# Attention with geometric penalties, then a mixture of routed and shared experts

A Trainium2 kernel in raw Bass, and a series of changes to it. Each change is traced through the code, then its result is given.

The kernel takes two batches of 2048 tokens through attention and then through sixteen routed and two shared experts. Each compute engine has its own instruction block and follows the same `run` schedule: batch 0's `inputs` and `attention`, then 72 expert steps per batch, with batch 1's `inputs` and `attention` placed among batch 0's steps. Attention covers 16 rows in 40 chunks of up to 512 columns. The scalar engine writes `row` (three slots) and `dx` (two halves), Pool subtracts `dx` from `row`, the vector engine turns `row` into a penalty on the scores, and the tensor engine works in eight PSUM banks. Counting semaphores order the engines against each other, and `Chain.settle` orders an engine's own dependent instructions.

## The inputs

The reference program's inputs, by name, type and shape:

~~~text
L0_attn_hidden_states: float32 [2, 2048, 128]
L0_attn_Wq: float32 [128, 128]
L0_attn_bq: float32 [128]
L0_attn_Wk: float32 [128, 128]
L0_attn_bk: float32 [128]
L0_attn_Wv: float32 [128, 128]
L0_attn_bv: float32 [128]
L0_attn_Wo: float32 [128, 128]
L0_attn_bo: float32 [128]
L0_attn_Wtq: float32 [2, 128]
L0_attn_btq: float32 [2]
L0_attn_Wfq: float32 [128, 2]
L0_attn_bfq: float32 [128]
L0_ffn_router_w: float32 [16, 128]
L0_ffn_bias: float32 [16]
L0_ffn_gate_w: float32 [16, 128, 128]
L0_ffn_up_w: float32 [16, 128, 128]
L0_ffn_down_w: float32 [16, 128, 128]
L0_ffn_sh_gate_w: float32 [128, 256]
L0_ffn_sh_up_w: float32 [128, 256]
L0_ffn_sh_down_w: float32 [256, 128]
L0_c: float32 [2, 128]
L0_wmod: float32 [128, 768]
~~~

## The kernel

This version passes the check below. Parts that the changes do not touch are left out, as marked.

~~~python
from contextlib import ExitStack
import numpy as np
import concourse.bass as bass
from concourse import mybir
F32 = mybir.dt.float32
BF16 = mybir.dt.bfloat16
F16 = mybir.dt.float16
U32 = mybir.dt.uint32
ALU = mybir.AluOpType
ACT = mybir.ActivationFunctionType
X = mybir.AxisListType.X
P = 128
NB = 2
N = 2048
BLK = N // P
W = 512
CH = N // W
PER = W // P
E = 16
NS = 2
EX = E + NS
GRP = 4
EPG = E // GRP
TOP = 4
SCALE = 2.5
EPS = 1e-5
NEAR = 0.25
WEDGE = 2.4417243e-4
HUGE = float(2.0 ** 90)
HUGER = float(2.0 ** 110)
FEAT = 27
TINY = 1e-30
QK_UP = 16.0
H_UP = 32.0
W_UP = 64.0
G_UP = 32.0
ROWS = 3
PIECE = EX // 2
STEPS = EX * CH
PIECES = 13
PIECE_EVERY = 2
VALUES_AT = ((7, 8), (11, 12))
CHUNKS_ROW = [i // PER + 1 for i in range(BLK)]
CHUNKS_BEFORE = [sum(CHUNKS_ROW[:i]) for i in range(BLK + 1)]
NCH = CHUNKS_BEFORE[BLK]
CHUNKS = [(i, c) for i in range(BLK) for c in range(CHUNKS_ROW[i])]
EXP_AT = {CHUNKS_BEFORE[i + 1]: i for i in range(BLK)}
TURN_AT = {n + CHUNKS_ROW[i] + 1: n for n, (i, c) in enumerate(CHUNKS)}
RISE_AT = {CHUNKS_BEFORE[i - 2] + CHUNKS_ROW[i - 3]: i for i in range(ROWS, BLK)}
MEASURES_AT = {0: [2]}
for slot, i in RISE_AT.items():
    for c in range(CHUNKS_ROW[i]):
        MEASURES_AT.setdefault(slot + c, []).append(CHUNKS_BEFORE[i] + c)
PRODUCT_AT = {slot + 1: n for slot, n in TURN_AT.items()}
FINISH_AT = {slot: CHUNKS[n][0] for slot, n in PRODUCT_AT.items() if CHUNKS[n][1] == CHUNKS_ROW[CHUNKS[n][0]] - 1}
SLOTS = max(PRODUCT_AT) + 1
ROOT_AT = {slot: i // PER for slot, i in FINISH_AT.items() if i % PER == PER - 1}
NORM_AT = {slot + 1: g for slot, g in ROOT_AT.items() if g < CH - 1}
SHIFT_AT = {slot + 1: g for slot, g in NORM_AT.items()}
SPLIT_AT = {slot + 1: g for slot, g in SHIFT_AT.items()}
BASE_AT = {9: 2, 20: 3}
WEIGHTS_AT = {12: 0, 17: 1, 25: 2, 30: 3, 35: 4, 40: 5}
ROOTS = 3 + CH
EARLY = (0, (CH - 1) * PER)
LAST = ((CH - 1) * PER, BLK)
ROUTE_PARTS = 6
LOGITS_AT = max(SPLIT_AT) + 1
ROUTE_AT = {LOGITS_AT + 1 + n: n for n in range(ROUTE_PARTS)}
HALVES = ((0, 6), (6, 12))
COMB_AT = {LOGITS_AT + 1 + ROUTE_PARTS + n: n for n in range(len(HALVES))}
LATE_STEPS = 8
class Chain:
    def __init__(self, engine, semaphore):
        self.engine, self.semaphore, self.n = engine, semaphore, 0
    def step(self, instruction):
        instruction.then_inc(self.semaphore, 1)
        self.n += 1
    def settle(self):
        self.engine.wait_ge(self.semaphore, self.n)
def build(nc, hs, Wq, bq, Wk, bk, Wv, bv, Wo, bo, Wtq, btq, Wfq, bfq, router_w, router_b,
          gate_w, up_w, down_w, sh_gate_w, sh_up_w, sh_down_w, cvec, wmod, out):
    ctx = ExitStack()
    with ctx:
        def sb(name, shape, dt=F32):
            return ctx.enter_context(nc.sbuf_tensor(name, shape, dt))
        def sem(name):
            return ctx.enter_context(nc.semaphore(name))
        bank = [ctx.enter_context(nc.psum_tensor(f"bank{i}", [P, W], F32)) for i in range(8)]
# ... lines 89 to 199 left out
        SMALL = 16
        def batch_view(t):
            return t.rearrange("b (n p) d -> p (b n) d", p=P)
        def run(inputs, attention, step, late):
            for k in range(PIECES):
                inputs(0, k)
            for n in range(SLOTS):
                attention(0, n)
            for s in range(NB * STEPS + 3):
                step(s)
                b, t = divmod(s, STEPS)
                if b < NB and t < LATE_STEPS:
                    late(b, t)
                if b + 1 < NB:
                    n = t - PIECE_EVERY * PIECES
                    if n < 0 and t % PIECE_EVERY == 0:
                        inputs(b + 1, t // PIECE_EVERY)
                    if 0 <= n < SLOTS:
                        attention(b + 1, n)
        def ring(b, which, n):
            first, second = ((0, 3), (1, 4), (2, 5), (7, 6))[which]
            return bank[second if b == 0 and n % 2 else first]
        def norm_bank(which, g):
            if which == 0:
                return bank[g % 2]
            return bank[7 if g == CH - 1 else 2]
        def value_bank(b, g):
            return bank[g % 2 + (3 if b == 0 else 0)]
        def turned_features(n):
            return (frT, flT)[n // 2][:, (n % 2) * 8 * P:(n % 2 + 1) * 8 * P]
        FEAT_BANK = (2, 0, 1, 2)
        def behind(b):
            return 2 if b == 0 else 1
        def smooth(s):
            return s < (NB - 1) * STEPS
        def ends_chunk(s, lag):
            return s >= lag and (s - lag) % EX == EX - 1
        @block.sync
        def _(sp):
# ... lines 239 to 241 left out
            for dst, src in ((wq, Wq), (wk, Wk), (wv, Wv), (wo, Wo), (rw, router_w), (wtq, Wtq), (wfq, Wfq)):
                sp.dma_start(dst[:, :], src).then_inc(small_loaded, 16)
            for n, src in enumerate((bq, bk, bv, bo, bfq)):
                sp.dma_start(cols[:, n:n + 1], src.rearrange("(d o) -> d o", o=1)).then_inc(small_loaded, 16)
            sp.dma_start(btq_bc[:, :], btq.rearrange("(o d) -> o d", o=1).broadcast_to([P, 2])).then_inc(small_loaded, 16)
            sp.dma_start(rb_bc[:, :], router_b.rearrange("(o d) -> o d", o=1).broadcast_to([P, E])).then_inc(small_loaded, 16)
            sp.wait_ge(x_loaded, 16)
            sp.dma_start(x[:, BLK:, :], batch_view(hs)[:, BLK:NB * BLK, :]).then_inc(x_loaded, 16)
# ... lines 250 to 268 left out
        def _(pool):
# ... lines 270 to 296 left out
            for k in range(3):
                chain.settle()
                chain.step(pool.affine_select(out=selw[:, :, :], in_=selw[:, :, :], compare_op=ALU.not_equal,
                                              fill=G_UP / (H_UP * W_UP) ** 2 / 2, base=-E * k, pattern=[[-1, E], [0, P]],
                                              channel_multiplier=1))
            chain.step(pool.affine_select(out=tri[:, :, :], in_=tri[:, :, :], compare_op=ALU.is_ge, fill=1.0,
                                          base=0, pattern=[[-1, GRP], [1, GRP]], channel_multiplier=0))
            chain.step(pool.memset(selx[0:3, :], HUGE))
            chain.step(pool.affine_select(out=sely[:, :], in_=sely[:, :], compare_op=ALU.is_ge, fill=0.0,
                                          base=-(FEAT - 3), pattern=[[0, P]], channel_multiplier=1))
            chain.step(pool.tensor_copy(iota[:, :], iotai[:, :]))
            chain.step(pool.memset(fr[:, :, 18:21], 1.0))
            chain.step(pool.memset(fl[:, :, 21:24], HUGE))
            chain.settle()
            pool.sem_inc(consts_ready, 1)
            def power(dst, src, exponent, count):
                pool.wait_ge(root_asked, count)
                pool.tensor_tensor(dst, src, exponent, ALU.pow).then_inc(root_ready, 1)
            def split(n):
                pool.wait_ge(stage_loaded[n % 2], (n // 2 + 1) * (16, 32)[n % 2])
                w, dst = stage[:, n % 2, :, :], (wg, wu, wd)[n // 2]
                lot = slice(n % 2 * PIECE, (n % 2 + 1) * PIECE)
                chain.step(pool.tensor_scalar(w, w, W_UP, None, ALU.mult)); chain.settle()
                chain.step(pool.tensor_copy(dst[:, 0, lot, :], w)); chain.settle()
                pool.tensor_tensor(dst[:, 1, lot, :], w, dst[:, 0, lot, :], ALU.subtract).then_inc(stage_used, 1)
            def base(b, g):
                if g == 0:
                    pool.wait_ge(set_dve, 4)
                    pool.wait_ge(unit_ready, b + 1)
                    pool.wait_ge(norm_ready, 2 * BLK * b + BLK)
                blocks = range(g * PER, (g + 1) * PER)
                own = x[:, b * BLK + g * PER:b * BLK + (g + 1) * PER, :]
                for k, i in enumerate(blocks):
                    chain.step(pool.tensor_scalar(share[:, k, :], own[:, k, :], mv[:, i, 0:1], rs[:, i:i + 1],
                                                  ALU.subtract, ALU.mult))
                chain.settle()
                for n, op in ((3, ALU.mult), (2, ALU.add)):
                    chain.step(pool.tensor_tensor(share[:, :, :], share[:, :, :],
                                                  terms[:, b, n:n + 1, :].broadcast_to([P, PER, P]), op))
                    chain.settle()
                for n in range(2):
                    chain.step(pool.tensor_tensor(own, own, share[:, :, :], ALU.add)); chain.settle()
                    for k, i in enumerate(blocks):
                        chain.step(pool.tensor_scalar(share[:, k, :], terms[:, b, n, :], unit[:, i, n:n + 1], None,
                                                      ALU.mult))
                    chain.settle()
                pool.tensor_tensor(own, own, share[:, :, :], ALU.add).then_inc(base_ready, 1)
                pool.wait_ge(base_ready, CH * b + g + 1)
            def measure(b, m):
                i, c = CHUNKS[m]
                w = min(W, (i + 1) * P - c * W)
                pool.wait_ge(dx_ready, NCH * b + m + 1)
                o = row[:, i % ROWS, c * W:c * W + w]
                pool.tensor_tensor(o, o, dx[:, m % 2, 0:w], ALU.subtract).then_inc(measure_ready, 1)
            def inputs(b, k):
                if k == 0:
                    power(rs[:, :], ve[:, :], minus_half[:, :], ROOTS * b + 1)
                if k == 5:
                    power(runit[:, :], nrm[:, :], minus_half[:, :], ROOTS * b + 2)
                if k == 7:
                    power(sdv[:, :], var[:, :], half[:, :], ROOTS * b + 3)
                if k in (8, 9):
                    base(b, k - 8)
                if k == PIECES - 1:
                    for m in range(2):
                        measure(b, m)
            def attention(b, n):
                for m in MEASURES_AT.get(n, ()):
                    measure(b, m)
                if n in ROOT_AT:
                    lot = slice(ROOT_AT[n] * PER, (ROOT_AT[n] + 1) * PER)
                    power(rs[:, lot], ve[:, lot], minus_half[:, lot], ROOTS * b + 4 + ROOT_AT[n])
                if n in BASE_AT:
                    base(b, BASE_AT[n])
                if b == 0 and n in WEIGHTS_AT:
                    split(WEIGHTS_AT[n])
            def step(s):
                if s < NB * STEPS:
                    pool.wait_ge(act_high, s + 1)
                    if s >= 3:
                        pool.wait_ge(down_made, s - 2)
                    pool.tensor_tensor(gp[:, s % 3, 1, :], act_g[:, s % 2, :], gp[:, s % 3, 0, :], ALU.subtract)\
                        .then_inc(act_split, 1)
            def late(b, t):
                pass
            run(inputs, attention, step, late)
        @block.scalar
        def _(act):
# ... lines 385 to 387 left out
            def shift(b, which, g):
                act.wait_ge(norm_turned, 2 * CH * b + which * CH + g + 1)
                src = norm_bank(which, g)
                act.activation(hT[:, g * W:(g + 1) * W], src[:, :], ACT.Identity,
                               bias=md[:, 3 * which, b:b + 1], scale=md[:, 3 * which + 1, b:b + 1])\
                   .then_inc(h_ready, 1)
            def rise(b, i):
                if i >= ROWS:
                    act.wait_ge(probs_turned, NCH * b + CHUNKS_BEFORE[i - ROWS + 1])
                L = (i + 1) * P
                act.activation(row[:, i % ROWS, 0:L], yb[:, 0:L], ACT.Abs, bias=nyi[:, i:i + 1])\
                   .then_inc(rise_ready, 1)
            def offsets(b, m):
                i, c = CHUNKS[m]
                w = min(W, (i + 1) * P - c * W)
                if m >= 2:
                    act.wait_ge(measure_ready, NCH * b + m - 1)
                act.wait_ge(rise_ready, BLK * b + i + 1)
                act.activation(dx[:, m % 2, 0:w], xb[:, c * W:c * W + w], ACT.Identity, bias=nxi[:, i:i + 1])\
                   .then_inc(dx_ready, 1)
            def mixture_input(b, g):
                shift(b, 1, g)
                act.wait_ge(h_ready, 2 * CH * b + CH + g + 1)
                if b:
                    act.wait_ge(up_made, STEPS * (b - 1) + EX * (g + 1))
                lot = slice(g * W, (g + 1) * W)
                act.mul(h2[:, 0, lot], hT[:, lot], H_UP).then_inc(mix_high, 1)
            def inputs(b, k):
                if 1 <= k <= CH:
                    shift(b, 0, k - 1)
                elif 5 <= k <= 8:
                    for m in (2 * (k - 5), 2 * (k - 5) + 1):
                        act.wait_ge(q_made, 2 * CH * b + m + 1)
                        act.activation((qT, kT)[m // CH][:, 0, m % CH * W:(m % CH + 1) * W], bank[m % 2][:, :],
                                       ACT.Identity, bias=colu[:, m // CH:m // CH + 1]).then_inc(high_ready, 1)
                if k in VALUES_AT[b]:
                    for g in (2 * VALUES_AT[b].index(k), 2 * VALUES_AT[b].index(k) + 1):
                        act.wait_ge(v_made, CH * b + g + 1)
                        act.copy(v[:, g * PER:(g + 1) * PER, :], value_bank(b, g)[:, :]).then_inc(v_ready, 1)
                if k == 9:
                    for n in (0, 2):
                        act.wait_ge(feat_turned, 4 * b + n + 1)
                        act.copy(turned_features(n), bank[FEAT_BANK[n]][0:FEAT, :].bitcast(BF16))\
                           .then_inc(feat_copied[0], 1)
                if k == 10:
                    for g in range(CH):
                        act.wait_ge(spread_made[1], CH * b + g + 1)
                        act.copy(yb[:, g * W:(g + 1) * W], bank[g % 2][:, :]).then_inc(spread_ready[1], 1)
                if k == PIECES - 1:
                    for m in range(2):
                        act.wait_ge(spread_ready[m], CH * (b + 1))
                    for i in range(ROWS):
                        rise(b, i)
                    for m in range(2):
                        offsets(b, m)
            def attention(b, n):
                if n in TURN_AT:
                    m = TURN_AT[n]
                    i, g = CHUNKS[m]
                    w = min(W, (i + 1) * P - g * W)
                    act.wait_ge(probs_turned, NCH * b + m + 1)
                    if m >= 2:
                        act.wait_ge(turned_used, NCH * b + m - 1)
                    act.copy(ptr[:, m % 2, 0:w], ring(b, 2, m)[:, 0:w]).then_inc(turned_copied, 1)
                if n in EXP_AT:
                    i = EXP_AT[n]
                    L = (i + 1) * P
                    act.wait_ge(max_ready, BLK * b + i + 1)
                    act.activation(row[:, i % ROWS, 0:L], row[:, i % ROWS, 0:L], ACT.Exp, bias=nmx[:, i:i + 1],
                                   accum_out=rsum[:, i:i + 1]).then_inc(probs_ready, 1)
                if n in RISE_AT:
                    rise(b, RISE_AT[n])
                for m in MEASURES_AT.get(n, ()):
                    offsets(b, m)
                if n in SHIFT_AT:
                    mixture_input(b, SHIFT_AT[n])
                if n == LOGITS_AT:
                    sigmoid(b, EARLY, bank[2], 0)
            def sigmoid(b, lot, src, n):
                act.wait_ge(logits_made, 2 * b + n + 1)
                act.activation(sig[:, lot[0]:lot[1], :], src[:, 0:(lot[1] - lot[0]) * E], ACT.Tanh,
                               scale=0.5 / (H_UP * W_UP)).then_inc(sig_ready, 1)
            def late(b, t):
                if t == 1:
                    mixture_input(b, CH - 1)
                if t == 3:
                    sigmoid(b, LAST, bank[7], 1)
            def step(s):
                if s < NB * STEPS:
                    act.wait_ge(gate_made, s + 1)
                    if s >= 2:
                        act.wait_ge(act_ready, s - 1)
                    func, half_of = (ACT.Tanh, 0.5) if smooth(s) else (ACT.Silu, 1.0)
                    act.activation(sg[:, s % 2, :], bank[3][:, :], func, scale=half_of / (H_UP * W_UP))\
                       .then_inc(silu_ready, 1)
                if 1 <= s <= NB * STEPS:
                    act.wait_ge(act_ready, s)
                    if s >= 4:
                        act.wait_ge(down_made, s - 3)
                    act.copy(gp[:, (s - 1) % 3, 0, :], act_g[:, (s - 1) % 2, :]).then_inc(act_high, 1)
                if ends_chunk(s, 2):
                    f = (s - 2) // EX
                    act.wait_ge(down_made, EX * (f + 1))
                    if f:
                        act.wait_ge(out_ready, f)
                    act.mul(ysb[:, :], bank[6][:, :], 1 / (G_UP * W_UP)).then_inc(y_copied, 1)
            run(inputs, attention, step, late)
        @block.tensor
        def _(pe):
# ... lines 497 to 515 left out
            mm(bank[4][:, 0:P], wv[:, :], wT[:, 2, :], start=True, stop=True)
            mm(bank[4][:, P:P + 1], wT[:, 2, :], cols[:, 2:3], start=True, stop=True).then_inc(set_pe, 1)
            def pair(out_bank, weights, data, start=True, stop=True):
                mm(out_bank, weights[0], data[0], start=start, stop=False)
                mm(out_bank, weights[0], data[1], start=False, stop=False)
                return mm(out_bank, weights[1], data[0], start=False, stop=stop)
            def turn_norm(b, which, g):
                if which == 0 and g >= 2:
                    pe.wait_ge(h_ready, 2 * CH * b + g - 1)
                pe.wait_ge(norm_ready, 2 * BLK * b + which * BLK + (g + 1) * PER)
                dst = norm_bank(which, g)
                for k in range(PER):
                    last = pe.transpose(dst[:, k * P:(k + 1) * P], xn[:, g % 2 * PER + k, :], ident[:, :])
                last.then_inc(norm_turned, 1)
            def inputs(b, k):
# ... lines 531 to 539 left out
                if k == 6:
                    pe.wait_ge(part_ready, 2 * b + 1)
                    mm(bank[2][:, 0:2], ones[:, :], part[:, :], start=True, stop=True).then_inc(part_summed, 1)
                if k == 7:
                    pe.wait_ge(part_ready, 2 * b + 2)
                    mm(bank[2][:, 0:5], ones[:, :], mpart[:, :], start=True, stop=True).then_inc(part_summed, 1)
                if 5 <= k <= 8:
                    for m in (2 * (k - 5), 2 * (k - 5) + 1):
                        if m >= 2:
                            pe.wait_ge(q_ready, 2 * CH * b + m - 1)
                        mm(bank[m % 2][:, :], wT[:, m // CH, :], hT[:, m % CH * W:(m % CH + 1) * W],
                           start=True, stop=True).then_inc(q_made, 1)
                if k == 6 and b == 0:
                    pe.wait_ge(set_dve, 3)
# ... lines 554 to 579 left out
                if k == 10:
                    for m in range(2):
                        pe.wait_ge(feat_copied[m], 2 * (b + 1))
                    for g in range(CH):
                        lot = frT[:, g * W:(g + 1) * W]
                        if g >= 2:
                            pe.wait_ge(spread_ready[1], CH * b + g - 1)
                        mm(bank[g % 2][:, :], sely[:, :], lot, start=True, stop=True).then_inc(spread_made[1], 1)
                        if g:
                            pe.wait_ge(spread_ready[0], CH * b + g)
                        mm(bank[2][:, :], selx[:, :], lot, start=True, stop=True).then_inc(spread_made[0], 1)
            def attention(b, n):
                lag = behind(b)
# ... lines 593 to 596 left out
                if n < NCH:
                    i, c = CHUNKS[n]
                    w = min(W, (i + 1) * P - c * W)
                    if n >= lag:
                        pe.wait_ge(dist_used, NCH * b + n - lag + 1)
                    d = ring(b, 1, n)
                    diag = c == CHUNKS_ROW[i] - 1
# ... lines 604 to 607 left out
                    if n >= lag:
                        pe.wait_ge(scores_masked, NCH * b + n - lag + 1)
                    pair(ring(b, 0, n)[:, 0:w], [qT[:, h, i * P:(i + 1) * P] for h in range(2)],
                         [kT[:, h, c * W:c * W + w] for h in range(2)]).then_inc(scores_made, 1)
                if n in TURN_AT:
# ... lines 613 to 615 left out
                    if m >= lag:
                        pe.wait_ge(turned_copied, NCH * b + m - lag + 1)
                    norms, combs = sum(at < n for at in SHIFT_AT), sum(at < n for at in COMB_AT)
                    if norms:
# ... lines 620 to 629 left out
                if n in PRODUCT_AT:
                    m = PRODUCT_AT[n]
                    i, g = CHUNKS[m]
                    pe.wait_ge(turned_copied, NCH * b + m + 1)
                    if i == 0 and b:
                        pe.wait_ge(comb_copied, 3 * b)
# ... lines 636 to 642 left out
                if n in SHIFT_AT or n == LOGITS_AT or n in COMB_AT:
                    turned = sum(at <= n for at in TURN_AT)
                    pe.wait_ge(turned_copied, NCH * b + turned)
                if n in SHIFT_AT:
                    turn_norm(b, 1, SHIFT_AT[n])
# ... lines 648 to 655 left out
            def logits(b, lot, dst):
                pe.wait_ge(mix_split, CH * b + lot[1] // PER)
                for i in range(*lot):
                    last = pair(dst[:, (i - lot[0]) * E:(i - lot[0] + 1) * E],
                                [h2[:, h, i * P:(i + 1) * P] for h in range(2)], [rT[:, h, :] for h in range(2)])
                last.then_inc(logits_made, 1)
            def turn_weights(lot, dst):
                for i in range(*lot):
                    last = pe.transpose(dst[0:3 * E, :].bitcast(BF16)[:, (i - lot[0]) * P:(i - lot[0] + 1) * P],
                                        cpart[:, i, :, :], identb[:, :])
                last.then_inc(comb_turned, 1)
            def late(b, t):
                if t == 1:
                    pe.wait_ge(row_ready, BLK * (b + 1))
                    turn_norm(b, 1, CH - 1)
                if t == 3:
                    logits(b, LAST, bank[7])
                if t == LATE_STEPS - 1:
                    pe.wait_ge(comb_ready, 2 * (b + 1))
                    turn_weights(LAST, bank[7])
            def step(s):
                b, e, c = s // STEPS, s % EX, s // EX % CH
                data = [h2[:, h, c * W:(c + 1) * W] for h in range(2)]
                if s == 0:
                    pe.wait_ge(scores_masked, NCH)
                    pe.wait_ge(turned_copied, NCH)
                    pe.wait_ge(row_ready, BLK)
                    pe.wait_ge(stage_used, 6)
                if s < NB * STEPS:
                    if e == 0 and c in (0, CH - 1):
                        pe.wait_ge(mix_split, CH * b + (CH if c else CH - 1))
                        pe.wait_ge(comb_copied, 3 * b + (3 if c else 2))
                    if s:
                        pe.wait_ge(hidden_ready if smooth(s - 1) else silu_ready, s)
                    pair(bank[3][:, :], [wg[:, h, e, :] for h in range(2)], data).then_inc(gate_made, 1)
                    if e < E:
                        if E * (s // EX) + e:
                            pe.wait_ge(silu_weighted, E * (s // EX) + e)
                        mm(bank[5][:, :], selw[:, e, :], combT[:, c * W:(c + 1) * W], start=True, stop=True)\
                            .then_inc(weight_made, 1)
                def up():
                    if s:
                        pe.wait_ge(act_ready, s)
                    pair(bank[4][:, :], [wu[:, h, e, :] for h in range(2)], data).then_inc(up_made, 1)
                if ends_chunk(s, 3):
                    f = (s - 3) // EX
                    pe.wait_ge(y_copied, f + 1)
                    for k in range(PER):
                        last = pe.transpose(bank[6][:, k * P:(k + 1) * P], ysb[:, k * P:(k + 1) * P], ident[:, :])
                    last.then_inc(y_turned, 1)
                    if s < NB * STEPS:
                        up()
                if 2 <= s < NB * STEPS + 2:
                    d = s - 2
                    pe.wait_ge(act_split, d + 1)
                    if d % EX == 0 and d:
                        pe.wait_ge(out_scaled, d // EX)
                    pair(bank[6][:, :], [wd[:, h, d % EX, :] for h in range(2)],
                         [gp[:, d % 3, h, :] for h in range(2)], start=(d % EX == 0), stop=(d % EX == EX - 1))\
                        .then_inc(down_made, 1)
                if s < NB * STEPS and not ends_chunk(s, 3):
                    up()
            run(inputs, attention, step, late)
        @block.vector
        def _(dve):
            chain = Chain(dve, dve_step)
            step, settle = chain.step, chain.settle
            def ask_root(lot):
                settle()
                dve.tensor_scalar(ve[:, lot], mv[:, lot, 1], EPS, None, ALU.add).then_inc(root_asked, 1)
            def input_stats(b):
                dve.wait_ge(x_loaded, 16 * (b + 1))
                for i in range(BLK):
                    step(dve.bn_stats(st[:, i, :], x[:, b * BLK + i, :]))
                settle()
                for i in range(BLK):
                    step(dve.bn_aggr(mv[:, i, :], st[:, i, :]))
                ask_root(slice(0, BLK))
# ... lines 734 to 795 left out
            def stats(b, i):
                step(dve.bn_stats(st[:, i, :], x[:, b * BLK + i, :])); settle()
                step(dve.bn_aggr(mv[:, i, :], st[:, i, :]))
            def layer_norm(b, which, g):
                if g >= 2 or which or b:
                    dve.wait_ge(norm_turned, 2 * CH * b + which * CH + g - 1)
                for k in range(PER):
                    i = g * PER + k
                    dve.tensor_scalar(xn[:, g % 2 * PER + k, :], x[:, b * BLK + i, :], mv[:, i, 0:1], rs[:, i:i + 1],
                                      ALU.subtract, ALU.mult).then_inc(norm_ready, 1)
            def inputs(b, k):
                if k == 0:
# ... lines 808 to 813 left out
                if k == 5:
# ... lines 815 to 824 left out
                    step(dve.tensor_tensor(nrm[:, :], sq[:, :, 0], sq[:, :, 1], ALU.add)); settle()
                    dve.tensor_scalar(nrm[:, :], nrm[:, :], 1e-24, None, ALU.max).then_inc(root_asked, 1)
                if k == 6:
                    dve.wait_ge(part_summed, 2 * b + 1)
# ... lines 829 to 839 left out
                if k == 7:
                    dve.wait_ge(root_ready, ROOTS * b + 2)
                    if b:
                        dve.wait_ge(base_ready, CH * b)
                    dve.tensor_tensor(unit[:, :, :], qp[:, :, :], runit[:, :].unsqueeze(2).broadcast_to([P, BLK, 2]),
                                      ALU.mult).then_inc(unit_ready, 1)
                    dve.wait_ge(part_summed, 2 * b + 2)
                    step(dve.tensor_copy(msum[:, :], bank[2][:, 0:5])); settle()
                    step(dve.tensor_tensor(m2[:, 0:4], msum[:, 0:4], msum[:, 0:4], ALU.mult))
                    step(dve.tensor_copy(m2[:, 4:5], msum[:, 4:5])); settle()
                    step(dve.tensor_tensor(m2[:, :], m2[:, :], vw[:, :], ALU.mult)); settle()
                    step(dve.tensor_reduce(var[:, :], m2[:, :], X, ALU.add)); settle()
                    dve.tensor_scalar(var[:, :], var[:, :], TINY, None, ALU.max).then_inc(root_asked, 1)
                    step(dve.tensor_copy(quant[:, :, 0:2], qc[:, :, :]))
                    step(dve.tensor_scalar(quant[:, :, 2], qc[:, :, 1], 1.0 / WEDGE, None, ALU.mult))
                    step(dve.tensor_scalar(quant[:, :, 3], mom[:, 3, :], -1.0, None, ALU.mult))
                    settle()
                    step(dve.tensor_scalar(nxi[:, :], quant[:, :, 0], -HUGE, None, ALU.mult))
                    step(dve.tensor_scalar(nyi[:, :], quant[:, :, 2], -HUGE, None, ALU.mult))
                if k == 8:
                    dve.wait_ge(root_ready, ROOTS * b + 3)
                    step(dve.tensor_scalar(sdv[:, :], sdv[:, :], 1.25, None, ALU.mult)); settle()
                    step(dve.scalar_tensor_tensor(out=thr[:, :], in0=msum[:, 3:4], scalar=2.0 / N, in1=sdv[:, :],
                                                  op0=ALU.mult, op1=ALU.add))
                    settle()
                    step(dve.tensor_scalar(quant[:, :, 4], quant[:, :, 3], thr[:, 0:1], None, ALU.add)); settle()
                    step(dve.tensor_copy(parts[:, 0, :, :], quant[:, :, :])); settle()
                    step(dve.tensor_tensor(rest[:, :, :], quant[:, :, :], parts[:, 0, :, :], ALU.subtract)); settle()
                    step(dve.tensor_copy(parts[:, 1, :, :], rest[:, :, :])); settle()
                    step(dve.tensor_tensor(rest[:, :, :], rest[:, :, :], parts[:, 1, :, :], ALU.subtract)); settle()
                    step(dve.tensor_copy(parts[:, 2, :, :], rest[:, :, :])); settle()
                    def by_part(a):
                        return parts[:, :, :, a].rearrange("p s i -> p i s")
                    for a in range(2):
                        o = 9 * a
                        step(dve.tensor_scalar(fl[:, :, o:o + 9].rearrange("p i (s t) -> p i s t", t=3),
                                               by_part(a).unsqueeze(3).broadcast_to([P, BLK, 3, 3]),
                                               2 * HUGE, None, ALU.mult))
                        step(dve.tensor_copy(fr[:, :, o:o + 9].rearrange("p i (s t) -> p i s t", s=3),
                                             by_part(a).unsqueeze(2).broadcast_to([P, BLK, 3, 3])))
                    step(dve.tensor_scalar(fl[:, :, 18:21], by_part(4), HUGE, None, ALU.mult))
                    step(dve.tensor_copy(fr[:, :, 21:24], by_part(3)))
                    step(dve.tensor_copy(fr[:, :, 24:27], by_part(2)))
                    settle()
                    dve.sem_inc(feat_ready, 1)
                if k == 7 and b == 0:
                    spread_terms()
                if 6 <= k <= 9:
                    for m in (2 * (k - 6), 2 * (k - 6) + 1):
                        q, n, lot = (qT, kT)[m // CH], m // CH, slice(m % CH * W, (m % CH + 1) * W)
                        dve.wait_ge(high_ready, 2 * CH * b + m + 1)
                        dve.scalar_tensor_tensor(out=q[:, 1, lot], in0=bank[m % 2][:, :], scalar=colu[:, n:n + 1],
                                                 in1=q[:, 0, lot], op0=ALU.add, op1=ALU.subtract)\
                           .then_inc(q_ready, 1)
                if k == 9:
                    for n in (1, 3):
                        dve.wait_ge(feat_turned, 4 * b + n + 1)
                        dve.tensor_copy(turned_features(n), bank[FEAT_BANK[n]][0:FEAT, :].bitcast(BF16))\
                           .then_inc(feat_copied[1], 1)
                if k == 10:
                    for g in range(CH):
                        dve.wait_ge(spread_made[0], CH * b + g + 1)
                        dve.tensor_copy(xb[:, g * W:(g + 1) * W], bank[2][:, :])\
                           .then_inc(spread_ready[0], 1)
            def split_input(b, g):
                lot = slice(g * W, (g + 1) * W)
                dve.wait_ge(mix_high, CH * b + g + 1)
                dve.scalar_tensor_tensor(out=h2[:, 1, lot], in0=hT[:, lot], scalar=H_UP, in1=h2[:, 0, lot],
                                         op0=ALU.mult, op1=ALU.subtract).then_inc(mix_split, 1)
            def attention(b, n):
                if n < NCH:
                    i, c = CHUNKS[n]
                    L = (i + 1) * P
                    o = row[:, i % ROWS, :]
                    dve.wait_ge(measure_ready, NCH * b + n + 1)
                    w = min(W, L - c * W)
                    dve.wait_ge(dist_made, NCH * b + n + 1)
                    dve.scalar_tensor_tensor(out=pen[:, n % 2, 0:w], in0=ring(b, 1, n)[:, 0:w], scalar=0.0,
                                             in1=o[:, c * W:c * W + w], op0=ALU.min, op1=ALU.min)\
                       .then_inc(dist_used, 1)
                    dve.wait_ge(dist_used, NCH * b + n + 1)
                    dve.wait_ge(scores_made, NCH * b + n + 1)
                    dve.tensor_tensor_reduce(o[:, c * W:c * W + w], ring(b, 0, n)[:, 0:w], pen[:, n % 2, 0:w],
                                             float(P) ** -0.5 / QK_UP ** 2, -3.0e38, ALU.add, ALU.max,
                                             mx[:, i, c:c + 1]).then_inc(scores_masked, 1)
                    if c == CHUNKS_ROW[i] - 1:
                        dve.wait_ge(scores_masked, NCH * b + n + 1)
                        dve.tensor_reduce(nmx[:, i:i + 1], mx[:, i, 0:c + 1], X, ALU.max, negate=True)\
                           .then_inc(max_ready, 1)
                if n in FINISH_AT:
                    i = FINISH_AT[n]
                    dve.wait_ge(probs_ready, BLK * b + i + 1)
                    step(dve.reciprocal(rinv[:, i:i + 1], rsum[:, i:i + 1])); settle()
                    dve.wait_ge(turned_used, NCH * b + CHUNKS_BEFORE[i + 1])
                    dve.wait_ge(base_ready, CH * b + i // PER + 1)
                    own = x[:, b * BLK + i, :]
                    dve.scalar_tensor_tensor(out=own, in0=ring(b, 3, i)[:, 0:P], scalar=rinv[:, i:i + 1],
                                             in1=own, op0=ALU.mult, op1=ALU.add).then_inc(row_ready, 1)
                    dve.wait_ge(row_ready, BLK * b + i + 1)
                    stats(b, i)
                if n in ROOT_AT:
                    ask_root(slice(ROOT_AT[n] * PER, (ROOT_AT[n] + 1) * PER))
                if n in NORM_AT:
                    dve.wait_ge(root_ready, ROOTS * b + 4 + NORM_AT[n])
                    layer_norm(b, 1, NORM_AT[n])
                if n in SPLIT_AT:
                    split_input(b, SPLIT_AT[n])
                if n in ROUTE_AT:
                    routing(b, EARLY, ROUTE_AT[n])
                if n in COMB_AT:
                    copy_weights(b, HALVES[COMB_AT[n]], COMB_AT[n], bank[2])
            def late(b, t):
                if t == 0:
                    dve.wait_ge(root_ready, ROOTS * (b + 1))
                    layer_norm(b, 1, CH - 1)
                if t == 2:
                    split_input(b, CH - 1)
                if 4 <= t < 4 + ROUTE_PARTS // 2:
                    for part_of in (2 * (t - 4), 2 * (t - 4) + 1):
                        routing(b, LAST, part_of)
                if t == LATE_STEPS - 1:
                    copy_weights(b, LAST, 2, bank[7])
            def copy_weights(b, lot, n, src):
                dve.wait_ge(comb_turned, 3 * b + n + 1)
                if b:
                    dve.wait_ge(weight_made, E * (CH * (b - 1) + lot[1] // PER))
                dve.tensor_copy(combT[:, lot[0] * P:lot[1] * P],
                                src[0:3 * E, :].bitcast(BF16)[:, 0:(lot[1] - lot[0]) * P]).then_inc(comb_copied, 1)
            def routing(b, lot, part_of):
                cut = slice(*lot)
                count = lot[1] - lot[0]
# ... lines 971 to 974 left out
                if part_of == 0:
                    dve.wait_ge(sig_ready, 2 * b + (1 if lot == EARLY else 2))
                    step(dve.tensor_scalar(sig_, sig_, 1.0, 0.5, ALU.add, ALU.mult)); settle()
                    step(dve.tensor_tensor(score_, sig_, rb_bc[:, :].unsqueeze(1).broadcast_to([P, count, E]), ALU.add))
# ... lines 979 to 1077 left out
_INS = ["L0_attn_hidden_states", "L0_attn_Wq", "L0_attn_bq", "L0_attn_Wk", "L0_attn_bk", "L0_attn_Wv",
# ... lines 1079 to 1081 left out
def kernel(**inputs):
# ... lines 1083 to 1086 left out
    for name in _INS:
        a = np.ascontiguousarray(inputs[name])
        arrays[f"in_{name}"] = a
        args.append(nc.dram_tensor(f"in_{name}", a.shape, mybir.dt.from_np(a.dtype), kind="ExternalInput").ap())
    args.append(nc.dram_tensor("out_x", (NB, N, P), F32, kind="ExternalOutput").ap())
# ... lines 1092 to 1095 left out
~~~

## The check

Each version is built for the chip and then run in the instruction-level simulator with its race detector on. The run must end, and the outputs must be finite and agree with the reference within bounds. A version can fail by a data race (a PSUM bank conflict among them), a semaphore race, a deadlock, NaN or inf, wrong values, a read of memory that it has not written, or a refusal by the build. The simulator fills memory that was never written with NaN and refuses most reads of bytes that still belong to an earlier tile.

## Change 1, to the kernel above

~~~diff
--- before.py
+++ after.py
@@ -58,8 +58,8 @@
 NORM_AT = {slot + 1: g for slot, g in ROOT_AT.items() if g < CH - 1}
 SHIFT_AT = {slot + 1: g for slot, g in NORM_AT.items()}
 SPLIT_AT = {slot + 1: g for slot, g in SHIFT_AT.items()}
-BASE_AT = {9: 2, 20: 3}
-WEIGHTS_AT = {12: 0, 17: 1, 25: 2, 30: 3, 35: 4, 40: 5}
+BASE_AT = {first + n: (g, n) for g, first in ((1, 0), (2, 10), (3, 22)) for n in range(4)}
+WEIGHTS_AT = {6: 0, 7: 1, 16: 2, 19: 3, 29: 4, 34: 5}
 ROOTS = 3 + CH
 EARLY = (0, (CH - 1) * PER)
 LAST = ((CH - 1) * PER, BLK)
@@ -219,6 +219,8 @@
         def ring(b, which, n):
             first, second = ((0, 3), (1, 4), (2, 5), (7, 6))[which]
             return bank[second if b == 0 and n % 2 else first]
+        def by_pool(b):
+            return b > 0
         def norm_bank(which, g):
             if which == 0:
                 return bank[g % 2]
@@ -319,23 +321,30 @@
                 chain.step(pool.tensor_scalar(w, w, W_UP, None, ALU.mult)); chain.settle()
                 chain.step(pool.tensor_copy(dst[:, 0, lot, :], w)); chain.settle()
                 pool.tensor_tensor(dst[:, 1, lot, :], w, dst[:, 0, lot, :], ALU.subtract).then_inc(stage_used, 1)
-            def base(b, g):
-                if g == 0:
+            def base(b, g, part_of):
+                if g == 0 and part_of == 0:
                     pool.wait_ge(set_dve, 4)
                     pool.wait_ge(unit_ready, b + 1)
                     pool.wait_ge(norm_ready, 2 * BLK * b + BLK)
                 blocks = range(g * PER, (g + 1) * PER)
                 own = x[:, b * BLK + g * PER:b * BLK + (g + 1) * PER, :]
-                for k, i in enumerate(blocks):
-                    chain.step(pool.tensor_scalar(share[:, k, :], own[:, k, :], mv[:, i, 0:1], rs[:, i:i + 1],
-                                                  ALU.subtract, ALU.mult))
-                chain.settle()
-                for n, op in ((3, ALU.mult), (2, ALU.add)):
-                    chain.step(pool.tensor_tensor(share[:, :, :], share[:, :, :],
-                                                  terms[:, b, n:n + 1, :].broadcast_to([P, PER, P]), op))
+                def add_to_x():
+                    return pool.tensor_tensor(own, own, share[:, :, :], ALU.add)
+                def spread(n):
+                    return terms[:, b, n:n + 1, :].broadcast_to([P, PER, P])
+                if part_of == 0:
+                    for k, i in enumerate(blocks):
+                        chain.step(pool.tensor_scalar(share[:, k, :], own[:, k, :], mv[:, i, 0:1], rs[:, i:i + 1],
+                                                      ALU.subtract, ALU.mult))
                     chain.settle()
-                for n in range(2):
-                    chain.step(pool.tensor_tensor(own, own, share[:, :, :], ALU.add)); chain.settle()
+                    chain.step(pool.tensor_tensor(share[:, :, :], share[:, :, :], spread(3), ALU.mult))
+                    chain.settle()
+                if part_of == 1:
+                    chain.step(pool.tensor_tensor(share[:, :, :], share[:, :, :], spread(2), ALU.add))
+                    chain.settle()
+                    chain.step(add_to_x()); chain.settle()
+                if part_of >= 2:
+                    n = part_of - 2
                     for k, i in enumerate(blocks):
                         chain.step(pool.tensor_scalar(share[:, k, :], terms[:, b, n, :], unit[:, i, n:n + 1], None,
                                                       ALU.mult))
@@ -355,19 +364,19 @@
                     power(runit[:, :], nrm[:, :], minus_half[:, :], ROOTS * b + 2)
                 if k == 7:
                     power(sdv[:, :], var[:, :], half[:, :], ROOTS * b + 3)
-                if k in (8, 9):
-                    base(b, k - 8)
-                if k == PIECES - 1:
+                if 8 <= k < 12:
+                    base(b, 0, k - 8)
+                if k == PIECES - 1 and by_pool(b):
                     for m in range(2):
                         measure(b, m)
             def attention(b, n):
-                for m in MEASURES_AT.get(n, ()):
+                for m in MEASURES_AT.get(n, ()) if by_pool(b) else ():
                     measure(b, m)
                 if n in ROOT_AT:
                     lot = slice(ROOT_AT[n] * PER, (ROOT_AT[n] + 1) * PER)
                     power(rs[:, lot], ve[:, lot], minus_half[:, lot], ROOTS * b + 4 + ROOT_AT[n])
                 if n in BASE_AT:
-                    base(b, BASE_AT[n])
+                    base(b, *BASE_AT[n])
                 if b == 0 and n in WEIGHTS_AT:
                     split(WEIGHTS_AT[n])
             def step(s):
@@ -401,7 +410,7 @@
                 i, c = CHUNKS[m]
                 w = min(W, (i + 1) * P - c * W)
                 if m >= 2:
-                    act.wait_ge(measure_ready, NCH * b + m - 1)
+                    act.wait_ge(measure_ready, NCH * (b - 1) + m - 1)
                 act.wait_ge(rise_ready, BLK * b + i + 1)
                 act.activation(dx[:, m % 2, 0:w], xb[:, c * W:c * W + w], ACT.Identity, bias=nxi[:, i:i + 1])\
                    .then_inc(dx_ready, 1)
@@ -438,7 +447,7 @@
                         act.wait_ge(spread_ready[m], CH * (b + 1))
                     for i in range(ROWS):
                         rise(b, i)
-                    for m in range(2):
+                    for m in range(2) if by_pool(b) else ():
                         offsets(b, m)
             def attention(b, n):
                 if n in TURN_AT:
@@ -457,7 +466,7 @@
                                    accum_out=rsum[:, i:i + 1]).then_inc(probs_ready, 1)
                 if n in RISE_AT:
                     rise(b, RISE_AT[n])
-                for m in MEASURES_AT.get(n, ()):
+                for m in MEASURES_AT.get(n, ()) if by_pool(b) else ():
                     offsets(b, m)
                 if n in SHIFT_AT:
                     mixture_input(b, SHIFT_AT[n])
@@ -911,7 +920,13 @@
                     i, c = CHUNKS[n]
                     L = (i + 1) * P
                     o = row[:, i % ROWS, :]
-                    dve.wait_ge(measure_ready, NCH * b + n + 1)
+                    if by_pool(b):
+                        dve.wait_ge(measure_ready, NCH * (b - 1) + n + 1)
+                    elif c == 0:
+                        dve.wait_ge(rise_ready, BLK * b + i + 1)
+                        step(dve.scalar_tensor_tensor(out=o[:, 0:L], in0=xb[:, 0:L], scalar=nxi[:, i:i + 1],
+                                                      in1=o[:, 0:L], op0=ALU.add, op1=ALU.subtract, reverse1=True))
+                        settle()
                     w = min(W, L - c * W)
                     dve.wait_ge(dist_made, NCH * b + n + 1)
                     dve.scalar_tensor_tensor(out=pen[:, n % 2, 0:w], in0=ring(b, 1, n)[:, 0:w], scalar=0.0,
~~~

`base` is cut into four parts over new slots, the weight splits move, and the vector engine subtracts the first batch's offsets itself. Two things are to be checked: whether the closing add into `own` with its `base_ready` increment runs once per group, and whether the `dx_ready` count that `measure` awaits can be reached when `offsets` runs only for the second batch.

`pool.tensor_tensor(own, own, share[:, :, :], ALU.add).then_inc(base_ready, 1)` and the wait after it stand outside every `part_of` test, so all four parts run them. For group 0 of batch 0 the awaited value is always 1. Part 0's add raises `base_ready` to 1 and is covered. Part 1's closing add reads `share` and raises the count to 2, but its wait for 1 is already met.

Part 2 then overwrites `share[:, 0, :]` with `terms[:, b, n, :]` times `unit`. The closing add is no chain step, so no `settle()` counts it either. Nothing orders the overwrite behind that read: a data race on `share`. Five adds also reach `own` where three belong, so the sums are wrong too.

Batch 1 alone calls `offsets`, yet `measure(1, 0)` awaits `dx_ready` at `NCH * b + m + 1`, 41. `offsets(1, 2)` awaits `measure_ready` at 1, so `dx_ready` stops at 2 and both engines block. That deadlock lies in batch 1; the race, at `k` = 10 of batch 0, comes first.

Verdict: it fails with a data race.

Result: the version failed with a data race.

~~~text
RaceCondition: Single-core race (core 0)
WRITE(share) without proper synchronization with prior op READ(share) which is Pool instruction #49, but this WRITE is only synchronized with Pool instructions through #48.
Prior Instruction I-186 :  PL TensorTensor wait:S[pool_step]>=39 out=[dt.float32@x_set:[[4096, 128], [1, 512]]] in=[dt.float32@x_set:[[4096, 128], [1, 512]], dt.float32@share_set:[[512, 128], [1, 512]]] op=AluOpType.add  update:S[base_ready]++1
[cut]
~~~

## Change 2, to the kernel above

This one passes the check and is taken as given; a later change starts from it.

~~~diff
--- before.py
+++ after.py
@@ -219,6 +219,8 @@
         def ring(b, which, n):
             first, second = ((0, 3), (1, 4), (2, 5), (7, 6))[which]
             return bank[second if b == 0 and n % 2 else first]
+        def by_pool(b):
+            return b > 0
         def norm_bank(which, g):
             if which == 0:
                 return bank[g % 2]
~~~

## Change 3, on top of change 2

~~~diff
--- before.py
+++ after.py
@@ -58,8 +58,8 @@
 NORM_AT = {slot + 1: g for slot, g in ROOT_AT.items() if g < CH - 1}
 SHIFT_AT = {slot + 1: g for slot, g in NORM_AT.items()}
 SPLIT_AT = {slot + 1: g for slot, g in SHIFT_AT.items()}
-BASE_AT = {9: 2, 20: 3}
-WEIGHTS_AT = {12: 0, 17: 1, 25: 2, 30: 3, 35: 4, 40: 5}
+BASE_AT = {first + n: (g, n) for g, first in ((1, 0), (2, 10), (3, 22)) for n in range(4)}
+WEIGHTS_AT = {6: 0, 7: 1, 16: 2, 19: 3, 29: 4, 34: 5}
 ROOTS = 3 + CH
 EARLY = (0, (CH - 1) * PER)
 LAST = ((CH - 1) * PER, BLK)
@@ -321,33 +321,43 @@
                 chain.step(pool.tensor_scalar(w, w, W_UP, None, ALU.mult)); chain.settle()
                 chain.step(pool.tensor_copy(dst[:, 0, lot, :], w)); chain.settle()
                 pool.tensor_tensor(dst[:, 1, lot, :], w, dst[:, 0, lot, :], ALU.subtract).then_inc(stage_used, 1)
-            def base(b, g):
-                if g == 0:
+            def base(b, g, part_of):
+                if g == 0 and part_of == 0:
                     pool.wait_ge(set_dve, 4)
                     pool.wait_ge(unit_ready, b + 1)
                     pool.wait_ge(norm_ready, 2 * BLK * b + BLK)
                 blocks = range(g * PER, (g + 1) * PER)
                 own = x[:, b * BLK + g * PER:b * BLK + (g + 1) * PER, :]
-                for k, i in enumerate(blocks):
-                    chain.step(pool.tensor_scalar(share[:, k, :], own[:, k, :], mv[:, i, 0:1], rs[:, i:i + 1],
-                                                  ALU.subtract, ALU.mult))
-                chain.settle()
-                for n, op in ((3, ALU.mult), (2, ALU.add)):
-                    chain.step(pool.tensor_tensor(share[:, :, :], share[:, :, :],
-                                                  terms[:, b, n:n + 1, :].broadcast_to([P, PER, P]), op))
+                def add_to_x():
+                    return pool.tensor_tensor(own, own, share[:, :, :], ALU.add)
+                def spread(n):
+                    return terms[:, b, n:n + 1, :].broadcast_to([P, PER, P])
+                if part_of == 0:
+                    for k, i in enumerate(blocks):
+                        chain.step(pool.tensor_scalar(share[:, k, :], own[:, k, :], mv[:, i, 0:1], rs[:, i:i + 1],
+                                                      ALU.subtract, ALU.mult))
                     chain.settle()
-                for n in range(2):
-                    chain.step(pool.tensor_tensor(own, own, share[:, :, :], ALU.add)); chain.settle()
+                    chain.step(pool.tensor_tensor(share[:, :, :], share[:, :, :], spread(3), ALU.mult))
+                    chain.settle()
+                if part_of == 1:
+                    chain.step(pool.tensor_tensor(share[:, :, :], share[:, :, :], spread(2), ALU.add))
+                    chain.settle()
+                    chain.step(add_to_x()); chain.settle()
+                if part_of >= 2:
+                    n = part_of - 2
                     for k, i in enumerate(blocks):
                         chain.step(pool.tensor_scalar(share[:, k, :], terms[:, b, n, :], unit[:, i, n:n + 1], None,
                                                       ALU.mult))
                     chain.settle()
-                pool.tensor_tensor(own, own, share[:, :, :], ALU.add).then_inc(base_ready, 1)
-                pool.wait_ge(base_ready, CH * b + g + 1)
+                    if n == 0:
+                        chain.step(add_to_x()); chain.settle()
+                    else:
+                        add_to_x().then_inc(base_ready, 1)
+                        pool.wait_ge(base_ready, CH * b + g + 1)
             def measure(b, m):
                 i, c = CHUNKS[m]
                 w = min(W, (i + 1) * P - c * W)
-                pool.wait_ge(dx_ready, NCH * b + m + 1)
+                pool.wait_ge(dx_ready, NCH * (b - 1) + m + 1)
                 o = row[:, i % ROWS, c * W:c * W + w]
                 pool.tensor_tensor(o, o, dx[:, m % 2, 0:w], ALU.subtract).then_inc(measure_ready, 1)
             def inputs(b, k):
@@ -357,19 +367,19 @@
                     power(runit[:, :], nrm[:, :], minus_half[:, :], ROOTS * b + 2)
                 if k == 7:
                     power(sdv[:, :], var[:, :], half[:, :], ROOTS * b + 3)
-                if k in (8, 9):
-                    base(b, k - 8)
-                if k == PIECES - 1:
+                if 8 <= k < 12:
+                    base(b, 0, k - 8)
+                if k == PIECES - 1 and by_pool(b):
                     for m in range(2):
                         measure(b, m)
             def attention(b, n):
-                for m in MEASURES_AT.get(n, ()):
+                for m in MEASURES_AT.get(n, ()) if by_pool(b) else ():
                     measure(b, m)
                 if n in ROOT_AT:
                     lot = slice(ROOT_AT[n] * PER, (ROOT_AT[n] + 1) * PER)
                     power(rs[:, lot], ve[:, lot], minus_half[:, lot], ROOTS * b + 4 + ROOT_AT[n])
                 if n in BASE_AT:
-                    base(b, BASE_AT[n])
+                    base(b, *BASE_AT[n])
                 if b == 0 and n in WEIGHTS_AT:
                     split(WEIGHTS_AT[n])
             def step(s):
@@ -403,7 +413,7 @@
                 i, c = CHUNKS[m]
                 w = min(W, (i + 1) * P - c * W)
                 if m >= 2:
-                    act.wait_ge(measure_ready, NCH * b + m - 1)
+                    act.wait_ge(measure_ready, NCH * (b - 1) + m - 1)
                 act.wait_ge(rise_ready, BLK * b + i + 1)
                 act.activation(dx[:, m % 2, 0:w], xb[:, c * W:c * W + w], ACT.Identity, bias=nxi[:, i:i + 1])\
                    .then_inc(dx_ready, 1)
@@ -459,7 +469,7 @@
                                    accum_out=rsum[:, i:i + 1]).then_inc(probs_ready, 1)
                 if n in RISE_AT:
                     rise(b, RISE_AT[n])
-                for m in MEASURES_AT.get(n, ()):
+                for m in MEASURES_AT.get(n, ()) if by_pool(b) else ():
                     offsets(b, m)
                 if n in SHIFT_AT:
                     mixture_input(b, SHIFT_AT[n])
@@ -913,7 +923,13 @@
                     i, c = CHUNKS[n]
                     L = (i + 1) * P
                     o = row[:, i % ROWS, :]
-                    dve.wait_ge(measure_ready, NCH * b + n + 1)
+                    if by_pool(b):
+                        dve.wait_ge(measure_ready, NCH * (b - 1) + n + 1)
+                    elif c == 0:
+                        dve.wait_ge(rise_ready, BLK * b + i + 1)
+                        step(dve.scalar_tensor_tensor(out=o[:, 0:L], in0=xb[:, 0:L], scalar=nxi[:, i:i + 1],
+                                                      in1=o[:, 0:L], op0=ALU.add, op1=ALU.subtract, reverse1=True))
+                        settle()
                     w = min(W, L - c * W)
                     dve.wait_ge(dist_made, NCH * b + n + 1)
                     dve.scalar_tensor_tensor(out=pen[:, n % 2, 0:w], in0=ring(b, 1, n)[:, 0:w], scalar=0.0,
~~~

`base` is cut into four parts over new slots, the weight splits move, and the vector engine subtracts the first batch's offsets, with the semaphore counts rebased. Two things are to be checked: whether the `scalar_tensor_tensor` with `reverse1` leaves in `row` what `measure` would have left, and whether every `dx_ready` increment that `measure` counts comes from the second batch's `offsets`.

`measure` leaves `o - dx`, where `dx` is `xb` plus `nxi`. In the new instruction `op0=ALU.add` forms that sum, and `reverse1=True` makes the subtraction `in1` minus the sum. It covers `0:L`, every chunk of the row. `rise_ready` at `i + 1` orders it after the rise, which itself follows the `spread_ready` waits for `xb`; `settle()` precedes the reads. `row` holds the same value.

The scalar engine's `inputs` still calls `offsets` twice in batch 0, so `dx_ready` enters batch 1 at 2, and the threshold `m + 1` proves only `offsets(1, m - 2)`. Another wait closes the gap. `run` places Pool's `step(s)` before its `measure` calls of iteration s, and that step awaits `act_high` at `s + 1`. The scalar engine gives that increment in `step(s + 1)`, behind iteration s's `offsets`. The Trainium skill's page "PSUM — Partial Sum Buffer" states that ScalarE's queue is strict FIFO and that engine-attached increments fire on completion, so each `dx` write precedes its read. `measure_ready` counts batch 1 alone, so from `m` = 2 the wait for `m - 1` protects each overwrite; `offsets(1, 0)` and `offsets(1, 1)` replace batch 0's writes, which nothing reads, behind the wait on `rise_ready`.

Verdict: it passes the check.

Result: the version passed the check.

## Change 4, on top of change 3

~~~diff
--- before.py
+++ after.py
@@ -450,7 +450,7 @@
                         act.wait_ge(spread_ready[m], CH * (b + 1))
                     for i in range(ROWS):
                         rise(b, i)
-                    for m in range(2):
+                    for m in range(2) if by_pool(b) else ():
                         offsets(b, m)
             def attention(b, n):
                 if n in TURN_AT:
~~~

The scalar engine's two `offsets` calls at the end of `inputs` are now made only for batches where `by_pool(b)` is true. Two things are to be checked: whether `dx_ready` then counts exactly the `offsets` that `measure` waits for in the second batch, and whether nothing in the first batch reads `dx` or waits on `dx_ready` or `measure_ready`.

The scalar engine calls `offsets` at the end of `inputs` and from `MEASURES_AT`, and both places now test `by_pool(b)`, false for batch 0 and true for batch 1. Batch 1 makes 2 + 1 + 37 = 40 calls in ascending chunk order; slots 4 and 5, for instance, list [5, 6] and [7, 8]. `measure(1, m)` awaits `NCH * (b - 1) + m + 1`, which is `m + 1`, the increment of `offsets(1, m)` itself. The thresholds run from 1 to 40, so the count is exact. Before reusing a half of `dx`, `offsets(1, m)` awaits `measure_ready` at `m - 1`, the increment of that half's last reader.

In batch 0, Pool's `measure` calls stand under `and by_pool(b)` and `if by_pool(b) else ()`, so none runs. The scalar engine's wait on `measure_ready` sits inside `offsets`, which is not called. The vector engine takes `elif c == 0:`, waits on `rise_ready`, and subtracts `xb` plus `nxi` from `row` without `dx`. The two dropped writes therefore had no reader in batch 0. Batch 1 writes `dx[:, m % 2, 0:w]` before reading that same width.

Verdict: it passes the check.

Result: the version passed the check.
